# A change to a kernel

A Trainium2 kernel in raw Bass. Each change is traced through the code before it is run; then its result is given, and at the end why.

## The inputs

From the reference program:

~~~python
kernel_name = 'mk_gnn_resnorm_d2_gnn_r32_375d34'
~~~

The reference program's inputs, by name, type and shape:

~~~text
x: float32 [3125, 256]
src: int32 [53125]
dst: int32 [53125]
edge_weight: float32 [53125]
L0_gnn_W_self: float32 [3, 256, 256]
L0_gnn_W_neigh: float32 [3, 256, 256]
L0_gnn_bias: float32 [3, 256]
~~~

## The kernel

This version passes the check below. Parts that the changes do not touch are left out, as marked.

~~~python
from contextlib import ExitStack
import concourse.bass as bass
from concourse import mybir
ALU = mybir.AluOpType
ACT = mybir.ActivationFunctionType
AX = mybir.AxisListType
F32 = mybir.dt.float32
F16 = mybir.dt.float16
I32 = mybir.dt.int32
N = 3125
D = 256
E = 53125
LAYERS = 3
NP = 125
NT = N // NP
G5 = 5
NG = N // G5
GT = NG // NT
WIN = 128
ROWS = E // NP
KT = D // 128
LO = 2048.0
# ... lines 23 to 30 stand in the diff
EARLY_BANKS = 2
GW = 56
GS = 7
# ... lines 34 to 37 left out
HI_MAX = 60000.0
SLOTS = 3
def before(v, period, slots):
    if v >= slots:
        return v - slots
    last = (period - 1) - ((period - 1 - v) % slots)
    return last - period
def after(engine, sem, count):
    if isinstance(count, int) and count <= 0:
        return
    engine.wait_ge(sem, count)
class Steps:
    def __init__(self, engine, sem):
        self.engine, self.sem, self.base, self.start, self.k = engine, sem, 0, 0, 0
# ... lines 52 to 57 left out
    def __call__(self, instruction):
        instruction.then_inc(self.sem, 1)
        self.k += 1
        self.engine.wait_ge(self.sem, self.start + self.k)
    def done(self):
        self.base += self.k
        self.start, self.k = self.base, 0
def build(nc, x, pairs, dst, heads, ew, w_self, w_neigh, bias, bias_cols, out, feat_t, g_feat, g_matrix):
    with ExitStack() as ctx:
        def sb(name, shape, dt):
            return ctx.enter_context(nc.sbuf_tensor(name, shape, dt))
        def ps(name, shape):
# ... lines 70 to 76 stand in the diff
        hot = hot_mem[:, :].rearrange("p (r s n) -> p r s n", r=2, s=2)
        early = sb("early", [128, 2 * 1088], F16)
        feat_in = sb("feat_in", [128, SLOTS, D], F32)
        feat_out = sb("feat_out", [128, SLOTS, D], F32)
        wn = sb("wn", [128, KT, D], F32)
        ws = sb("ws", [128, KT, D], F32)
        ident = sb("ident", [128, 128], F32)
# ... lines 84 to 86 left out
        win_j = sb("win_j", [NP, WIN], F32)
        rest_t = sb("rest", [128, 2 * D], F32)
        h_sb = sb("h", [NP, 2, D], F32)
        rest = rest_t[0:NP, :].rearrange("p (r f) -> p r f", r=2)
        degree = sb("degree", [NP, NT], F32)
        inv_deg = sb("inv_deg", [NP, NT], F32)
        square = sb("square", [NP, D], F32)
        squares = sb("squares", [NP, D], F32)
        small = sb("small", [NP, 64], F32)
        general = sb("general", [1, 1], I32)
# ... lines 97 to 102 stand in the diff
        ramp_d = late[:, 768:768 + D]
        slot_no = early[0:GW, 2048:2048 + WIN]
        tmp, tmp_i = counts_mem[:, :].bitcast(F32), counts_mem[:, :].bitcast(I32)
        def area(base, k, n, view=tmp):
            return view[:, base:base + k * n].rearrange("p (k n) -> p k n", k=k)
        rows_a, rows_b = tmp_i[:, 0:ROWS], tmp_i[:, 512:512 + ROWS]
        heads_i, heads_f = tmp_i[:, 1024:1024 + ROWS], tmp[:, 1536:1536 + ROWS]
        junk = tmp[:, 2048:2048 + ROWS]
# ... lines 111 to 113 left out
        src, jd = area(5632, 5, WIN), area(6272, 5, WIN)
        va, vb, vc, vd = (area(7168 + 640 * q, 5, WIN) for q in range(4))
        f_dst, f_src = area(9728, 5, WIN), area(10368, 5, WIN)
# ... lines 117 to 122 stand in the diff
        win_v, win_q = work[0:GW, 712:712 + WIN], work[0:GW, 840:840 + WIN]
        factor = work[:, 712:712 + 2 * D].rearrange("p (q f) -> p q f", q=2)
        turned = work[:, 1224:1224 + 3 * GW].rearrange("p (q g) -> p q g", q=3)
        hot_j = work[:, 1392:1392 + 5 * GW].rearrange("p (g j) -> p g j", j=5)
# ... lines 127 to 129 left out
        agg = [ps(f"agg{q}", [128, 512]) for q in range(3)]
        own = [ps(f"own{q}", [128, 512]) for q in range(2)]
# ... lines 132 to 142 stand in the diff
        constants, pool_step = sem("constants"), sem("pool_step")
        rows_at, windows_at = sem("rows_at"), sem("windows_at")
        dve_step, keys_ok, keys_turned, act_step = sem("dve_step"), sem("keys_ok"), sem("keys_turned"), sem("act_step")
        keys_kept = sem("keys_kept")
        hot_ok, summed, kept = sem("hot_ok"), sem("summed"), sem("kept")
        xt_kept, feat_read = sem("xt_kept"), sem("feat_read")
        msg_ok, hi_ok, rest_ok, lo_ok = sem("msg_ok"), sem("hi_ok"), sem("rest_ok"), sem("lo_ok")
        range_seen = sem("range_seen")
        agg_ok, h_ok = sem("agg_ok"), sem("h_ok")
        h_turned, ht_kept = sem("h_turned"), sem("ht_kept")
        late_ok, edges_ok, edges_turned, factor_ok, scattered, w1_ok = (
            sem("late_ok"), sem("edges_ok"), sem("edges_turned"), sem("factor_ok"), sem("scattered"), sem("w1_ok"))
        xb_ok, var_ok, root_ok, mixed, out_ok = (
            sem("xb_ok"), sem("var_ok"), sem("root_ok"), sem("mixed"), sem("out_ok"))
        checks_ok, checked, general_ok, special_done = (
            sem("checks_ok"), sem("checked"), sem("general_ok"), sem("special_done"))
        own_read = sem("own_read")
        var2_ok, root2_ok, res_ok = sem("var2_ok"), sem("root2_ok"), sem("res_ok")
        x_tiles = x.rearrange("(r p b) f -> r p b f", r=G5, p=NP)
# ... lines 162 to 169 stand in the diff
        def nth(n, j, b):
# ... lines 171 to 176 stand in the diff
                body(j)
        def gen(base, n, view=tmp):
# ... lines 179 to 205 left out
        def _(sp):
            sp.dma_start(heads_i, heads.rearrange("(a r) -> a r", a=1).broadcast_to([NP, ROWS])
                         ).then_inc(heads_in, 16)
            sp.dma_start(bias_t[:, :, :], bias_cols).then_inc(bias_in, 16)
            sp.dma_start(wn[:, :, :], neigh_w[0]).then_inc(wn_in, 16)
# ... lines 211 to 233 stand in the diff
                for j in range(G5):
# ... lines 235 to 244 stand in the diff
        @block.gpsimd
        def _(pool):
            nc.gpsimd.memset(ident[:, :], 0.0).then_inc(pool_step, 1)
            nc.gpsimd.iota(thr_i, pattern=[[NG, 5]], base=0, channel_multiplier=G5).then_inc(constants, 1)
            nc.gpsimd.iota(ramp, pattern=[[1, NP], [0, CW]], base=0, channel_multiplier=0,
                           allow_small_or_imprecise_dtypes=True).then_inc(constants, 1)
            pool.wait_ge(pool_step, 1)
            nc.gpsimd.affine_select(out=ident[:, :], in_=ident[:, :], compare_op=ALU.not_equal, fill=1.0,
                                    base=0, pattern=[[-1, 128]], channel_multiplier=1).then_inc(constants, 1)
            nc.gpsimd.memset(squares[:, :], 0.0).then_inc(range_seen, 1)
            nc.gpsimd.memset(square[:, :], 0.0).then_inc(range_seen, 1)
# ... lines 256 to 262 left out
            for t in range(5):
                nc.gpsimd.indirect_dma_start(
                    out=win_flat[:, t, :], out_offset=None, in_=pairs,
                    in_offset=bass.IndirectOffsetOnAxis(ap=start_i[:, t:t + 1], axis=0),
                    bounds_check=E, oob_is_err=False).then_inc(win_in, 16)
            nc.gpsimd.indirect_dma_start(
# ... lines 269 to 286 stand in the diff
                           allow_small_or_imprecise_dtypes=True).then_inc(late_ok, 1)
            nc.gpsimd.iota(ramp_d, pattern=[[1, D]], base=0, channel_multiplier=0,
# ... lines 289 to 295 stand in the diff
                pool.wait_ge(res_ok, G5 * j + b + 1)
                pool.dma_start(out_tiles[j, :, b, :], res_sb[:, b % 2, :]).then_inc(out_stored[b % 2], 16)
            def add_bias(j):
                for b in range(G5):
                    q = b % SLOTS
                    pool.wait_ge(x_loaded[q], 16 * nth(0, j, b))
                    nc.gpsimd.tensor_tensor(feat_out[0:NP, q, :], feat_out[0:NP, q, :], bias_row,
# ... lines 303 to 308 stand in the diff
            pool.wait_ge(out_stored[1], 16 * 10)
            nc.gpsimd.memset(square[:, :], 0.0).then_inc(special_done, 1)
# ... lines 311 to 339 left out
        def _(pe):
            pe.wait_ge(constants, 3)
            pe.wait_ge(wn_in, 16)
            def first_messages(j):
                def message(j, b):
                    j, b = (j - 1, b + G5) if b < 0 else (j, b)
# ... lines 346 to 360 stand in the diff
                        message(j, b - 1)
                return message
# ... lines 363 to 367 left out
            pe.wait_ge(rest_ok, NT)
            pe.wait_ge(xt_kept, NT)
            for bank, keys in ((own, vc), (turn, vd)):
                for t in range(5):
                    to = bank[t // 4][:, WIN * (t % 4):WIN * (t % 4) + NP]
                    ins = nc.tensor.transpose(to, keys[:, t, :], ident[0:NP, 0:NP])
# ... lines 374 to 404 stand in the diff
                    after(pe, out_ok, t)
                    for k in range(KT):
                        ins = nc.tensor.matmul(mix[0:NP, 0:D], ut_sb[:, b % G5 % 2, k, :], w1[:, k, :],
                                               start=(k == 0), stop=(k == KT - 1))
                    ins.then_inc(mixed, 1)
                def turn_edges():
                    pe.wait_ge(edges_ok, 1)
                    for q, window in enumerate((win_w, win_s, win_j)):
# ... lines 413 to 425 stand in the diff
                        lagged = not (isinstance(j, int) and j == 0 and b == 0)
                        read, base = (own_read, 0) if layer == 2 else (h_ok, NT * layer)
                        after(pe, read, base + G5 * j + before(b, G5, 3) + 1)
                        if build:
# ... lines 430 to 461 stand in the diff
                        row(j, build=True)
                    pe.wait_ge(kept, NB_ROW * G5)
                    row(G5 - 1)
                elif layer == 1:
                    row(0)
                    with pe.Fori(1, 3) as j:
                        row(j)
                    row(3, edges=True, scattering=True)
# ... lines 470 to 488 stand in the diff
            aggregate(0)
            messages_of(1)
# ... lines 491 to 499 stand in the diff
                with pe.Fori(0, ROWS) as r:
                    pe.wait_ge(g_key_ok, r + 1)
                    nc.tensor.transpose(turn[0][0:NP, 0:NP], g_keys, ident[0:NP, 0:NP]).then_inc(g_keys_t, 1)
                pe.wait_ge(g_in, 32)
                banks = agg + own + turn + [mix]
                for layer in range(LAYERS):
# ... lines 506 to 514 left out
                    with pe.Fori(0, NT) as t:
# ... lines 516 to 528 left out
                        if layer == 2:
# ... lines 530 to 538 left out
                            ins.then_inc(g_prod, 1)
            if_general(pe, general_path)
        @block.scalar
        def _(act):
            act.dma_start(rows_a, dst[0:E].rearrange("(p n) -> p n", n=ROWS)).then_inc(rows_in, 16)
            act.dma_start(rows_b, dst[1:E + 1].rearrange("(p n) -> p n", n=ROWS)).then_inc(rows_in, 16)
            def hi_of(layer, j, b):
                nc.scalar.activation(messages[:, G5 * j + b, 0:D], msg[b % 4][0:NP, 0:D], ACT.Copy).then_inc(hi_ok, 1)
            def first_row(j):
                def hi(j, b):
                    j, b = (j - 1, b + G5) if b < 0 else (j, b)
# ... lines 550 to 565 stand in the diff
                first_row(j)
            hi(G5, -1)
            act.wait_ge(keys_turned, 1)
            for bank, keys in ((own, key_src), (turn, key_dst)):
                nc.scalar.activation(keys[:, 0:4 * NP].rearrange("p (t g) -> p t g", t=4),
                                     bank[0][:, :].rearrange("p (t g) -> p t g", g=WIN)[:, :, 0:NP],
                                     ACT.Copy).then_inc(keys_kept, 1)
# ... lines 573 to 584 stand in the diff
            def keep_h(layer, j, b):
# ... lines 586 to 592 stand in the diff
                ins.then_inc(ht_kept, 1)
                act.wait_ge(ht_kept, t + 1)
                act.dma_start(feat_t[layer + 1, G5 * j + b], feat_out[:, q, 0:KT * NP]
                              ).then_inc(feat_stored[q], 16)
            def keep_both(j):
                for b in range(G5):
                    if not (isinstance(j, int) and b == 0):
                        keep_counts(j + 1, b, range(EARLY_BANKS))
                        keep_h(0, j, b - 1)
                        keep_counts(j + 1, b, range(EARLY_BANKS, NB_TILE))
                    else:
                        keep_counts(j + 1, b, range(NB_TILE))
# ... lines 605 to 611 stand in the diff
                act.wait_ge(range_seen, 2 * NT * layer + 2)
                def row(j):
# ... lines 614 to 624 stand in the diff
            act.wait_ge(edges_turned, 1)
            nc.scalar.activation(turned, turn[1][:, 0:3 * GW].rearrange("p (q g) -> p q g", q=3),
# ... lines 627 to 629 left out
            act.wait_ge(scattered, GW)
            for k, bank in enumerate((mix, turn[1])):
                nc.scalar.activation(w1[:, k, :], bank[:, 0:D], ACT.Copy).then_inc(w1_ok, 1)
# ... lines 633 to 693 left out
        def _(dve):
# ... lines 695 to 701 left out
            for t in range(5):
                step(v.tensor_scalar(junk, heads_f, thr[:, t:t + 1], 0.0, ALU.is_lt, ALU.add,
                                     accum_out=cnt[:, t:t + 1]))
            step(v.tensor_scalar(head_row, cnt, 1.0, 0.0, ALU.subtract, ALU.max))
            v.tensor_copy(row_i, head_row).then_inc(rows_at, 1)
# ... lines 707 to 712 stand in the diff
                step(v.tensor_scalar(junk[:, 0:NP], found_f[:, t, :], thr[:, t:t + 1], 0.0, ALU.is_lt, ALU.add,
                                     accum_out=fine[:, t:t + 1]))
# ... lines 715 to 717 left out
            def split(layer, tile, b):
                dve.wait_ge(hi_ok, NT * layer + tile + 1)
                after(dve, lo_ok, NT * layer + tile - b + before(b, G5, 2) + 1)
                v.tensor_tensor(rest[:, b % 2, :], msg[b % 4][0:NP, 0:D], messages[:, tile, 0:D],
                                ALU.subtract).then_inc(rest_ok, 1)
# ... lines 723 to 734 stand in the diff
            for t in range(5):
# ... lines 736 to 781 stand in the diff
                step(v.tensor_scalar(agg_sb[:, b % 2, :], agg[b % 3][0:NP, D:2 * D], 1.0 / LO, None, ALU.mult))
                step(v.tensor_tensor(agg_sb[:, b % 2, :], agg_sb[:, b % 2, :], agg[b % 3][0:NP, 0:D], ALU.add))
# ... lines 784 to 836 left out
            for t in range(3 * G5, NT):
                if t == 3 * G5 + 1:
                    dve.wait_ge(act_step, 1)
                    for j in range(5):
                        ins = v.tensor_scalar(hot_j[:, :, j], turned[:, 2, :], float(j), None, ALU.is_equal)
                    step(ins)
                first = (t - 3 * G5 - 1) * GS
                if 0 <= first < GW:
                    for g in range(first, first + GS):
                        make_factor(g)
# ... lines 847 to 865 stand in the diff
                v.bn_aggr(small[:, at + 6:at + 8], small[:, at:at + 6]).then_inc(var, 1)
# ... lines 867 to 880 left out
            def row2(j):
# ... lines 882 to 884 left out
                for b in range(G5):
# ... lines 886 to 894 left out
                    v.tensor_scalar(z, z, small[:, 6:7], small[:, 9:10], ALU.subtract, ALU.mult).then_inc(h_ok, 1)
            row2(0)
            with dve.Fori(1, G5) as j:
# ... lines 898 to 903 stand in the diff
                one = Steps(dve, g_step)
                one(v.tensor_copy(g_c[:, 0:1], g_part))
# ... lines 906 to 1004 left out
    feat_t = nc.dram_tensor("feat_t", (LAYERS, NT, 128, KT * NP), F32, kind="Internal").ap()
# ... lines 1006 to 1009 left out
~~~

## The check

Each version is built for the chip and then run in the instruction-level simulator with its race detector on. The run must end, and the outputs must be finite and agree with the reference within bounds. A version can fail by a data race, a semaphore race, a deadlock, NaN or inf, wrong values, a read of memory that it has not written, or a refusal by the build. The simulator fills memory that was never written with NaN and refuses most reads of bytes that still belong to an earlier tile.

## Change 1, to the kernel above

~~~diff
--- before.py
+++ after.py
@@ -23,8 +23,9 @@
 CHUNKS = (7, 6, 6, 6)
 CW = max(CHUNKS)
 STARTS = [sum(CHUNKS[:c]) for c in range(len(CHUNKS))]
-GB = 4
-NB_TILE = -(-GT // GB)
+BANKS = (4, 3, 3, 3, 3, 3, 3, 3)
+BANK_STARTS = [sum(BANKS[:u]) for u in range(len(BANKS))]
+NB_TILE = len(BANKS)
 NB_ROW = G5 * NB_TILE
 NC_ROW = G5 * len(CHUNKS)
 HEAD = 8
@@ -70,7 +71,8 @@
             return ctx.enter_context(nc.psum_tensor(name, shape, F32))
         def sem(name):
             return ctx.enter_context(nc.semaphore(name))
-        counts_mem = sb("counts", [NP, NT * G5 * NG + 1], F16)
+        counts_mem_wide = sb("counts", [128, NT * G5 * NG + 1], F16)
+        counts_mem = counts_mem_wide[0:NP, :]
         counts = counts_mem[:, 0:NT * G5 * NG].rearrange("p (a g) -> p a g", g=NG)
         messages = sb("messages", [NP, NT, 2 * D], F16)
         hot_mem = sb("hot", [128, 4 * NP * CW], F16)
@@ -97,6 +99,8 @@
         ramp = early[:, 0:NP * CW].rearrange("p (v n) -> p v n", n=CW)
         key_src = early[:, NP * CW:NP * CW + NG]
         key_dst = early[:, NP * CW + NG:NP * CW + 2 * NG]
+        h_16 = h_sb[:, :, :].rearrange("p r f -> p (r f)").bitcast(F16)
+        slot_j, no_use = h_16[:, 0:G5 * WIN].rearrange("p (k n) -> p k n", k=G5), h_16[:, 768:768 + WIN]
         late = early[:, :].bitcast(F32)
         w1 = late[:, 0:KT * D].rearrange("p (k n) -> p k n", k=KT)
         bias_row = late[0:NP, KT * D:KT * D + D]
@@ -117,6 +121,9 @@
         thr_i, thr = tmp_i[:, 11008:11013], tmp[:, 11016:11021]
         cnt, fine, head_row = tmp[:, 11024:11029], tmp[:, 11032:11037], tmp[:, 11040:11045]
         row_i, start_i = tmp_i[:, 11048:11053], tmp_i[:, 11056:11061]
+        x_turned = area(11072, G5, KT * NP, counts_mem_wide[:, :].bitcast(F32))
+        rest_all = area(12352, NT, D)
+        lo_scale = tmp[:, 18752:18752 + D]
         work = hot_mem[:, :].bitcast(F32)
         same = hot_mem[0:GW, 0:NL * WIN].rearrange("p (i n) -> p i n", n=WIN)
         win_k, last = hot_mem[0:GW, 1152:1152 + LW], hot_mem[0:GW, 1288:1288 + LW]
@@ -132,11 +139,12 @@
         turn = [ps(f"turn{q}", [128, 512]) for q in range(2)]
         mix = ps("mix", [128, 512])
         built = [turn[1], mix]
-        msg = own + agg[0:2]
+        msg = [own[1], agg[0], own[0], agg[1]]
         rows_in, heads_in = sem("rows_in"), sem("heads_in")
         found_in, win_in, win_w_in = sem("found_in"), sem("win_in"), sem("win_w_in")
         bias_in, bias_row_in, wn_in, ws_in = sem("bias_in"), sem("bias_row_in"), sem("wn_in"), sem("ws_in")
-        feat_loaded = [sem(f"feat_loaded{q}") for q in range(SLOTS)]
+        feat_loaded = [sem(f"feat_loaded{q}") for q in range(G5)]
+        x_turned_stored = [sem(f"x_turned_stored{q}") for q in range(G5)]
         feat_stored = [sem(f"feat_stored{q}") for q in range(SLOTS)]
         x_loaded = [sem(f"x_loaded{q}") for q in range(SLOTS)]
         out_stored = [sem(f"out_stored{q}") for q in range(2)]
@@ -162,8 +170,10 @@
         out_tiles = out.rearrange("(r p b) f -> r p b f", r=G5, p=NP)
         self_w = w_self.rearrange("l (k p) n -> l p k n", p=128)
         neigh_w = w_neigh.rearrange("l (k p) n -> l p k n", p=128)
-        def in_slot(q):
-            return feat_in[:, q, 0:KT * NP].rearrange("p (k n) -> p k n", k=KT)
+        def wide_slot(q):
+            return feat_in[:, q, :] if q < SLOTS else feat_out[:, (2, 0)[q - SLOTS], :]
+        def halves(slot):
+            return slot[:, 0:KT * NP].rearrange("p (k n) -> p k n", k=KT)
         def out_slot(q):
             return feat_out[:, q, 0:KT * NP].rearrange("p (k n) -> p k n", k=KT)
         per_row = [len([b for b in range(G5) if b % SLOTS == q]) for q in range(SLOTS)]
@@ -171,6 +181,10 @@
             if b < 0:
                 j, b = j - 1, b + G5
             return per_row[b % SLOTS] * (G5 * n + j) + b // SLOTS + 1
+        def loaded(n, j, b):
+            if n % 2:
+                return per_row[b % SLOTS] * (G5 * (n // 2) + j) + b // SLOTS + 1 + G5 * ((n + 1) // 2)
+            return (per_row[b] * G5 * (n // 2) if b < SLOTS else 0) + G5 * ((n + 1) // 2) + j + 1
         def rows(engine, body):
             body(0)
             with engine.Fori(1, G5) as j:
@@ -211,23 +225,38 @@
             sp.dma_start(ws[:, :, :], self_w[0]).then_inc(ws_in, 16)
             def load_x(j):
                 for b in range(G5):
-                    after(sp, feat_read, G5 * j + before(b, G5, SLOTS) + 1)
-                    sp.dma_start(feat_in[0:NP, b % SLOTS, :], x_tiles[j, :, b, :]
-                                 ).then_inc(feat_loaded[b % SLOTS], 16)
+                    after(sp, feat_read, G5 * j + b - G5 + 1)
+                    sp.dma_start(wide_slot(b)[0:NP, :], x_tiles[j, :, b, :]).then_inc(feat_loaded[b], 16)
             for j in range(G5):
                 load_x(j)
-            def load_features(layer, n, fresh):
+            def load_features(layer, n):
                 def load(j):
-                    if fresh:
+                    if n == 1:
+                        for q in range(G5 if j == 0 else 0):
+                            sp.wait_ge(x_turned_stored[q], 16 * G5)
+                    elif n % 2 == 0:
                         for q in range(SLOTS):
-                            sp.wait_ge(feat_stored[q], 16 * per_row[q] * (G5 * layer + j + 1))
+                            sp.wait_ge(feat_stored[q], 16 * per_row[q] * (G5 * (layer - 1) + j + 1))
                     for b in range(G5):
-                        sp.wait_ge(feat_read, NT * n + G5 * j + before(b, G5, SLOTS) + 1)
-                        sp.dma_start(feat_in[:, b % SLOTS, 0:KT * NP], feat_t[layer, G5 * j + b]
-                                     ).then_inc(feat_loaded[b % SLOTS], 16)
+                        q, slot = b % SLOTS, feat_in[:, b % SLOTS, :]
+                        if n % 2 == 0:
+                            q, slot = b, wide_slot(b)
+                            if j > 0:
+                                sp.wait_ge(feat_read, NT * n + G5 * (j - 1) + b + 1)
+                            elif b < SLOTS:
+                                sp.wait_ge(feat_read, NT * n + before(b, G5, SLOTS) + 1)
+                            else:
+                                out_q = (2, 0)[b - SLOTS]
+                                sp.wait_ge(feat_stored[out_q], 16 * per_row[out_q] * G5 * layer)
+                        elif j == 0 and b < SLOTS:
+                            sp.wait_ge(feat_read, NT * n - G5 + b + 1)
+                        else:
+                            sp.wait_ge(feat_read, NT * n + G5 * j + before(b, G5, SLOTS) + 1)
+                        sp.dma_start(slot[:, 0:KT * NP], feat_t[layer, G5 * j + b]).then_inc(feat_loaded[q], 16)
                         if n == 5:
                             if j == 0 and b < SLOTS:
-                                sp.wait_ge(feat_stored[b], 16 * per_row[b] * G5 * LAYERS)
+                                sp.wait_ge(feat_read, NT * n)
+                                sp.wait_ge(feat_stored[b], 16 * per_row[b] * G5 * (LAYERS - 1))
                             after(sp, h_ok, 2 * NT + G5 * j + before(b, G5, SLOTS) + 1)
                             sp.dma_start(feat_out[0:NP, b % SLOTS, :], x_tiles[j, :, b, :]
                                          ).then_inc(x_loaded[b % SLOTS], 16)
@@ -235,10 +264,10 @@
                     load(j)
             for layer in range(LAYERS):
                 if layer:
-                    load_features(layer, 2 * layer, True)
+                    load_features(layer, 2 * layer)
                     sp.wait_ge(feat_read, 2 * NT * layer)
                     sp.dma_start(ws[:, :, :], self_w[layer]).then_inc(ws_in, 16)
-                load_features(layer, 2 * layer + 1, layer == 0)
+                load_features(layer, 2 * layer + 1)
                 if layer + 1 < LAYERS:
                     sp.wait_ge(feat_read if layer else msg_ok, NT * (2 * layer + 1))
                     sp.dma_start(wn[:, :, :], neigh_w[layer + 1]).then_inc(wn_in, 16)
@@ -269,18 +298,27 @@
                 out=win_w[:, :], out_offset=None, in_=ew.rearrange("(n a) -> n a", a=1),
                 in_offset=bass.IndirectOffsetOnAxis(ap=start_i[:, 0:1], axis=0),
                 bounds_check=E, oob_is_err=False).then_inc(win_w_in, 16)
+            def see_tile(layer, j, b):
+                at = 2 * (NT * layer + G5 * j + b)
+                pool.wait_ge(hi_ok, NT * layer + G5 * j + b + 1)
+                pool.wait_ge(range_seen, at + 2)
+                tile = messages[:, G5 * j + b, 0:D]
+                nc.gpsimd.tensor_tensor(square[:, :], tile, tile, ALU.mult).then_inc(range_seen, 1)
+                pool.wait_ge(range_seen, at + 3)
+                nc.gpsimd.tensor_tensor(squares[:, :], squares[:, :], square[:, :], ALU.add).then_inc(range_seen, 1)
             def see_range(layer):
                 def row(j):
                     for b in range(G5):
-                        at = 2 * (NT * layer + G5 * j + b)
-                        pool.wait_ge(hi_ok, NT * layer + G5 * j + b + 1)
-                        pool.wait_ge(range_seen, at + 2)
-                        tile = messages[:, G5 * j + b, 0:D]
-                        nc.gpsimd.tensor_tensor(square[:, :], tile, tile, ALU.mult).then_inc(range_seen, 1)
-                        pool.wait_ge(range_seen, at + 3)
-                        nc.gpsimd.tensor_tensor(squares[:, :], squares[:, :], square[:, :], ALU.add
-                                                ).then_inc(range_seen, 1)
+                        see_tile(layer, j, b)
                 rows(pool, row)
+            nc.gpsimd.memset(lo_scale, LO).then_inc(pool_step, 1)
+            pool.wait_ge(pool_step, 2)
+            def low(j):
+                for b in range(G5):
+                    pool.wait_ge(rest_ok, G5 * j + b + 1)
+                    nc.gpsimd.tensor_tensor(messages[:, G5 * j + b, D:2 * D], rest_all[:, G5 * j + b, :], lo_scale,
+                                            ALU.mult).then_inc(lo_ok, 1)
+            rows(pool, low)
             see_range(0)
             pool.wait_ge(hot_ok, NC_ROW * G5)
             nc.gpsimd.iota(slot_no, pattern=[[1, WIN]], base=1, channel_multiplier=0,
@@ -289,7 +327,6 @@
                            allow_small_or_imprecise_dtypes=True).then_inc(late_ok, 1)
             pool.dma_start(bias_row, bias[LAYERS - 1:LAYERS, :].broadcast_to([NP, D])).then_inc(bias_row_in, 16)
             see_range(1)
-            see_range(2)
             pool.wait_ge(bias_row_in, 16)
             def store_out(j, b):
                 j, b = (j - 1, b + G5) if b < 0 else (j, b)
@@ -303,6 +340,7 @@
                                             ALU.add).then_inc(xb_ok, 1)
                     if not (isinstance(j, int) and b == 0):
                         store_out(j, b - 1)
+                    see_tile(2, j, b)
             rows(pool, add_bias)
             store_out(G5, -1)
             pool.wait_ge(out_stored[0], 16 * 15)
@@ -346,15 +384,15 @@
                     pe.wait_ge(xt_kept, G5 * j + b + 1)
                     after(pe, rest_ok, G5 * j + before(b, G5, 4) + 1)
                     for k in range(KT):
-                        ins = nc.tensor.matmul(msg[b % 4][0:NP, 0:D], out_slot(b % SLOTS)[:, k, :],
+                        ins = nc.tensor.matmul(msg[b % 4][0:NP, 0:D], halves(x_turned[:, b, :])[:, k, :],
                                                wn[:, k, :], start=(k == 0), stop=(k == KT - 1))
                     ins.then_inc(msg_ok, 1)
                 for b in range(G5):
-                    pe.wait_ge(feat_loaded[b % SLOTS], 16 * nth(0, j, b))
+                    pe.wait_ge(feat_loaded[b], 16 * loaded(0, j, b))
                     after(pe, xt_kept, G5 * j + before(b, G5, 2) + 1)
                     for k in range(KT):
                         ins = nc.tensor.transpose(turn[b % 2][:, k * NP:(k + 1) * NP],
-                                                  feat_in[0:NP, b % SLOTS, k * 128:(k + 1) * 128],
+                                                  wide_slot(b)[0:NP, k * 128:(k + 1) * 128],
                                                   ident[0:NP, 0:NP])
                     ins.then_inc(feat_read, 1)
                     if not (isinstance(j, int) and b == 0):
@@ -374,31 +412,32 @@
             ins.then_inc(keys_turned, 1)
             pe.wait_ge(keys_kept, 4)
             def count(j, b, g):
-                u = b * NB_TILE + g // GB
+                k = max(k for k in range(NB_TILE) if BANK_STARTS[k] <= g)
+                u, at = b * NB_TILE + k, (g - BANK_STARTS[k]) * NP
                 if g in STARTS:
                     pe.wait_ge(hot_ok, NC_ROW * j + b * len(CHUNKS) + STARTS.index(g) + 1)
-                if g % GB == 0:
+                if at == 0:
                     after(pe, kept, NB_ROW * j + before(u, NB_ROW, 2) + 1)
                 c = max(c for c in range(len(CHUNKS)) if STARTS[c] <= g)
                 one = [hot[:, (b * len(CHUNKS) + c) % 2, q, 0:NP * CHUNKS[c]].rearrange(
                     "p (v n) -> p v n", n=CHUNKS[c])[:, :, g - STARTS[c]] for q in range(2)]
-                ins = nc.tensor.matmul(built[u % 2][0:NP, g % GB * NP:(g % GB + 1) * NP], one[0], one[1],
+                ins = nc.tensor.matmul(built[u % 2][0:NP, at:at + NP], one[0], one[1],
                                        start=True, stop=True)
-                if g % GB == GB - 1 or g == GT - 1:
+                if at == (BANKS[k] - 1) * NP:
                     ins.then_inc(summed, 1)
             for b in range(G5):
                 for g in range(GT):
                     count(0, b, g)
+            def turn_h(layer, j, b):
+                t = NT * layer + G5 * j + b
+                pe.wait_ge(h_ok, t + 1)
+                after(pe, ht_kept, t)
+                for k in range(KT):
+                    ins = nc.tensor.transpose(turn[0][:, k * NP:(k + 1) * NP],
+                                              h_sb[:, b % G5 % 2, k * 128:(k + 1) * 128], ident[0:NP, 0:NP])
+                ins.then_inc(h_turned, 1)
             def aggregate(layer):
                 n = 2 * layer + 1
-                def turn_h(j, b):
-                    t = NT * layer + G5 * j + b
-                    pe.wait_ge(h_ok, t + 1)
-                    after(pe, ht_kept, t)
-                    for k in range(KT):
-                        ins = nc.tensor.transpose(turn[0][:, k * NP:(k + 1) * NP],
-                                                  h_sb[:, b % G5 % 2, k * 128:(k + 1) * 128], ident[0:NP, 0:NP])
-                    ins.then_inc(h_turned, 1)
                 def mix_h(j, b):
                     t = G5 * j + b
                     pe.wait_ge(ht_kept, 2 * NT + t + 1)
@@ -413,13 +452,12 @@
                         ins = nc.tensor.transpose(turn[1][:, q * GW:(q + 1) * GW], window[0:GW, :],
                                                   ident[0:GW, 0:GW])
                     ins.then_inc(edges_turned, 1)
-                def scatter(groups):
-                    for g in groups:
-                        pe.wait_ge(factor_ok, g + 1)
-                        for k, bank in enumerate((mix, turn[1])):
-                            ins = nc.tensor.matmul(bank[:, 5 * g:5 * g + 5], factor[:, g % 2, k * 128:(k + 1) * 128],
-                                                   hot_j[:, g, :], start=True, stop=True)
-                        ins.then_inc(scattered, 1)
+                def scatter(g):
+                    pe.wait_ge(factor_ok, g + 1)
+                    for k, bank in enumerate((mix, turn[1])):
+                        ins = nc.tensor.matmul(bank[:, 5 * g:5 * g + 5], factor[:, g % 2, k * 128:(k + 1) * 128],
+                                               hot_j[:, g, :], start=True, stop=True)
+                    ins.then_inc(scattered, 1)
                 def row(j, build=False, edges=False, scattering=False):
                     for b in range(G5):
                         tile = NT * layer + G5 * j + b
@@ -430,32 +468,33 @@
                             pe.wait_ge(kept, NB_ROW * (j + 1))
                         g = 0
                         for q in range(NT):
+                            if not lagged and q in (0, 4):
+                                pe.wait_ge(lo_ok, NT * (layer + 1) - (3 if q == 0 else 0))
                             ins = nc.tensor.matmul(agg[b % 3][0:NP, :], counts[:, G5 * q + b, bass.ds(j * NP, NP)],
                                                    messages[:, q, :], start=(q == 0), stop=(q == NT - 1))
                             if q == NT - 1:
                                 ins.then_inc(agg_ok, 1)
                             if q == 6:
-                                pe.wait_ge(feat_loaded[b % SLOTS], 16 * nth(n, j, b))
+                                pe.wait_ge(feat_loaded[b % SLOTS], 16 * loaded(n, j, b))
                                 after(pe, read, base + G5 * j + before(b, G5, 2) + 1)
                                 for k in range(KT):
-                                    ins = nc.tensor.matmul(own[b % 2][0:NP, 0:D], in_slot(b % SLOTS)[:, k, :],
+                                    ins = nc.tensor.matmul(own[b % 2][0:NP, 0:D], halves(feat_in[:, b % SLOTS, :])[:, k, :],
                                                            ws[:, k, :], start=(k == 0), stop=(k == KT - 1))
                                 ins.then_inc(feat_read, 1)
                             if q == 12 and lagged:
-                                turn_h(j, b - 1)
+                                turn_h(layer, j, b - 1)
                             if q == 20 and layer == 2 and lagged:
                                 mix_h(j, b - 1)
                             if q == 16 and edges and b == 0:
                                 turn_edges()
-                            if q == 16 and scattering and not (j == 3 and b == 0):
+                            if scattering and q >= 10 and q % 2 == 0 and (q - 10) // 2 < GS and not (j == 3 and b == 0):
                                 first = (G5 * (j - 3) + b - 1) * GS
                                 if first < GW:
-                                    scatter(range(first, first + GS))
+                                    scatter(first + (q - 10) // 2)
                             while build and q >= HEAD and g * (NT - HEAD) < (q - HEAD + 1) * GT:
                                 count(j + 1, b, g)
                                 g += 1
                 pe.wait_ge(ws_in, 16 * (layer + 1))
-                pe.wait_ge(lo_ok, NT * (layer + 1))
                 if layer == 0:
                     row(0, build=True)
                     with pe.Fori(1, G5 - 1) as j:
@@ -470,19 +509,26 @@
                     row(4, scattering=True)
                 else:
                     rows(pe, row)
-                turn_h(G5, -1)
                 if layer == 2:
+                    pe.wait_ge(checks_ok, 1)
+                    nc.tensor.matmul(turn[1][0:1, 0:2], small[:, 45:46], small[:, 43:45], start=True, stop=True
+                                     ).then_inc(checked, 1)
+                    turn_h(2, G5, -1)
                     mix_h(G5, -1)
             def messages_of(layer):
                 n = 2 * layer
                 pe.wait_ge(wn_in, 16 * (layer + 1))
-                pe.wait_ge(h_ok, NT * layer)
                 def row(j):
+                    first = isinstance(j, int) and j == 0
                     for b in range(G5):
-                        pe.wait_ge(feat_loaded[b % SLOTS], 16 * nth(n, j, b))
+                        if first and b == 0:
+                            pe.wait_ge(h_ok, NT * layer - 1)
+                        if first and b == 2:
+                            turn_h(layer - 1, G5, -1)
+                        pe.wait_ge(feat_loaded[b], 16 * loaded(n, j, b))
                         after(pe, rest_ok, NT * layer + G5 * j + before(b, G5, 4) + 1)
                         for k in range(KT):
-                            ins = nc.tensor.matmul(msg[b % 4][0:NP, 0:D], in_slot(b % SLOTS)[:, k, :],
+                            ins = nc.tensor.matmul(msg[b % 4][0:NP, 0:D], halves(wide_slot(b))[:, k, :],
                                                    wn[:, k, :], start=(k == 0), stop=(k == KT - 1))
                         ins.then_inc(feat_read, 1)
                 rows(pe, row)
@@ -491,9 +537,6 @@
             aggregate(1)
             messages_of(2)
             pe.wait_ge(w1_ok, 2)
-            pe.wait_ge(checks_ok, 1)
-            nc.tensor.matmul(turn[1][0:1, 0:2], small[:, 45:46], small[:, 43:45], start=True, stop=True
-                             ).then_inc(checked, 1)
             aggregate(2)
             def general_path():
                 pe.wait_ge(g_const, 3)
@@ -550,16 +593,16 @@
                     act.wait_ge(msg_ok, G5 * j + b + 1)
                     hi_of(0, j, b)
                 for b in range(G5):
-                    tile, q = G5 * j + b, b % SLOTS
+                    tile = G5 * j + b
                     act.wait_ge(feat_read, tile + 1)
-                    after(act, feat_stored[q], 16 * (nth(0, j, b) - 1))
-                    after(act, msg_ok, G5 * j + before(b, G5, SLOTS) + 1)
-                    nc.scalar.activation(feat_out[:, q, 0:KT * NP], turn[b % 2][:, 0:KT * NP],
+                    after(act, x_turned_stored[b], 16 * j)
+                    after(act, msg_ok, tile - G5 + 1)
+                    nc.scalar.activation(x_turned[:, b, :], turn[b % 2][:, 0:KT * NP],
                                          ACT.Copy).then_inc(xt_kept, 1)
                     if not (isinstance(j, int) and b == 0):
                         hi(j, b - 1)
                     act.wait_ge(xt_kept, tile + 1)
-                    act.dma_start(feat_t[0, tile], feat_out[:, q, 0:KT * NP]).then_inc(feat_stored[q], 16)
+                    act.dma_start(feat_t[0, tile], x_turned[:, b, :]).then_inc(x_turned_stored[b], 16)
                 return hi
             hi = first_row(0)
             with act.Fori(1, G5) as j:
@@ -573,12 +616,15 @@
                 nc.scalar.activation(keys[:, 4 * NP:NG], bank[1][:, 0:NP], ACT.Copy).then_inc(keys_kept, 1)
             act.wait_ge(bias_in, 16)
             act.wait_ge(win_w_in, 16)
+            act.wait_ge(lo_ok, NT)
+            for b in range(G5):
+                act.wait_ge(x_turned_stored[b], 16 * G5)
             def keep_counts(j, b, units):
                 for u in units:
-                    m = min(GB, GT - u * GB)
+                    m = BANKS[u]
                     act.wait_ge(summed, NB_ROW * j + b * NB_TILE + u + 1)
-                    nc.scalar.activation(counts[:, :, bass.ds(j * NP + b * GT + u * GB, m)],
-                                         built[(b * NB_TILE + u) % 2][0:NP, 0:m * NP].rearrange(
+                    nc.scalar.activation(counts[:, :, bass.ds(j * NP + b * GT + BANK_STARTS[u], m)],
+                                         built[u % 2][0:NP, 0:m * NP].rearrange(
                                              "p (m k) -> p k m", m=m), ACT.Copy).then_inc(kept, 1)
             for b in range(G5):
                 keep_counts(0, b, range(NB_TILE))
@@ -586,7 +632,7 @@
                 j, b = (j - 1, b + G5) if b < 0 else (j, b)
                 q, t = b % SLOTS, NT * layer + G5 * j + b
                 act.wait_ge(h_turned, t + 1)
-                act.wait_ge(feat_stored[q], 16 * (nth(layer + 1, j, b) - 1))
+                after(act, feat_stored[q], 16 * (nth(layer, j, b) - 1))
                 for k in range(KT):
                     ins = nc.scalar.activation(out_slot(q)[:, k, :], turn[0][:, k * NP:(k + 1) * NP], ACT.Relu,
                                                bias=bias_t[:, layer, k:k + 1])
@@ -605,7 +651,7 @@
             keep_both(0)
             with act.Fori(1, G5 - 1) as j:
                 keep_both(j)
-            for b in range(G5 + 1):
+            for b in range(G5):
                 keep_h(0, G5 - 1, b - 1)
             def keep_hi(layer):
                 act.wait_ge(agg_ok, NT * layer)
@@ -614,11 +660,14 @@
                     for b in range(G5):
                         act.wait_ge(feat_read, 2 * NT * layer + G5 * j + b + 1)
                         hi_of(layer, j, b)
+                        if isinstance(j, int) and b == 1:
+                            keep_h(layer - 1, G5, -1)
                 rows(act, row)
             keep_hi(1)
             def keep_row(j):
                 for b in range(G5):
-                    keep_h(1, j, b)
+                    if not (isinstance(j, int) and j == 0 and b == 0):
+                        keep_h(1, j, b - 1)
             keep_row(0)
             with act.Fori(1, 3) as j:
                 keep_row(j)
@@ -707,6 +756,15 @@
             dve.wait_ge(rows_in, 32)
             step(v.tensor_tensor(junk, rows_a, rows_b, ALU.is_gt))
             step(v.tensor_reduce(small[:, 41:42], junk, AX.X, ALU.max))
+            def first_rest(j, b):
+                tile = G5 * j + b
+                dve.wait_ge(hi_ok, tile + 1)
+                v.tensor_tensor(rest_all[:, tile, :], msg[b % 4][0:NP, 0:D], messages[:, tile, 0:D],
+                                ALU.subtract).then_inc(rest_ok, 1)
+            def first_rests(j):
+                for b in range(G5):
+                    first_rest(j, b)
+            first_rests(0)
             dve.wait_ge(found_in, 80)
             step(v.tensor_copy(found_f, found_i))
             for t in range(5):
@@ -723,12 +781,14 @@
                 dve.wait_ge(rest_ok, NT * layer + tile + 1)
                 v.tensor_scalar(messages[:, tile, D:2 * D], rest[:, b % 2, :], LO, None, ALU.mult).then_inc(lo_ok, 1)
             def split_rows(layer):
-                dve.wait_ge(agg_ok, NT * layer) if layer else None
+                dve.wait_ge(agg_ok, NT * layer)
+                dve.wait_ge(h_ok, NT * layer)
                 def row(j):
                     for b in range(G5):
                         split(layer, G5 * j + b, b)
                 rows(dve, row)
-            split_rows(0)
+            with dve.Fori(1, G5 - 1) as j:
+                first_rests(j)
             dve.wait_ge(win_in, 80)
             step(v.tensor_copy(f_src, win[:, :, :, 1]))
             step(v.tensor_copy(f_dst, win[:, :, :, 0]))
@@ -736,46 +796,49 @@
                 step(v.tensor_scalar(jd[:, t, :], f_dst[:, t, :], thr[:, t:t + 1], None, ALU.subtract))
             step(v.tensor_scalar(va, jd, 0.0, None, ALU.is_ge))
             step(v.scalar_tensor_tensor(out=va, in0=jd, scalar=4.0, in1=va, op0=ALU.is_le, op1=ALU.mult))
+            first_rest(G5 - 1, 0)
             step(v.tensor_scalar(vb, f_src, 1.0 / NG, -0.4992, ALU.mult, ALU.add))
             step(v.tensor_scalar(vb, vb, MAGIC, None, ALU.add))
             step(v.tensor_scalar(vb, vb, MAGIC, None, ALU.subtract))
             step(v.scalar_tensor_tensor(out=src, in0=vb, scalar=-float(NG), in1=f_src, op0=ALU.mult, op1=ALU.add))
+            first_rest(G5 - 1, 1)
             step(v.tensor_scalar(vc, src, 1.0 / G5, -0.4, ALU.mult, ALU.add))
             step(v.tensor_scalar(vc, vc, MAGIC, None, ALU.add))
             step(v.tensor_scalar(vc, vc, MAGIC, None, ALU.subtract))
             step(v.scalar_tensor_tensor(out=vd, in0=vc, scalar=-float(G5), in1=src, op0=ALU.mult, op1=ALU.add))
+            for b in range(2, G5):
+                first_rest(G5 - 1, b)
             step(v.scalar_tensor_tensor(out=vd, in0=vd, scalar=5.0, in1=jd, op0=ALU.mult, op1=ALU.add))
             step(v.scalar_tensor_tensor(out=vd, in0=vb, scalar=25.0, in1=vd, op0=ALU.mult, op1=ALU.add))
             step(v.scalar_tensor_tensor(out=vd, in0=vd, scalar=1.0, in1=va, op0=ALU.add, op1=ALU.mult))
             v.tensor_scalar(vd, vd, 1.0, None, ALU.subtract).then_inc(keys_ok, 1)
-            for j in range(G5):
-                for t in range(5):
-                    step(v.tensor_scalar(junk[:, 0:WIN], jd[:, t, :], float(j), 0.0, ALU.is_equal, ALU.add,
-                                         accum_out=degree[:, G5 * t + j:G5 * t + j + 1]))
+            step(v.scalar_tensor_tensor(out=slot_j, in0=jd, scalar=1.0, in1=va, op0=ALU.add, op1=ALU.mult))
             step(v.tensor_copy(win_s[:, :], f_src[:, 0, :]))
-            step(v.scalar_tensor_tensor(out=win_j[:, :], in0=jd[:, 0, :], scalar=1.0, in1=va[:, 0, :],
-                                        op0=ALU.add, op1=ALU.mult))
-            step(v.tensor_scalar(win_j[:, :], win_j[:, :], 1.0, None, ALU.subtract))
-            step(v.tensor_scalar(inv_deg[:, :], degree[:, :], 1.0, None, ALU.max))
-            step(v.reciprocal(inv_deg[:, :], inv_deg[:, :]))
-            step(v.scalar_tensor_tensor(out=inv_deg[:, :], in0=degree[:, :], scalar=0.0, in1=inv_deg[:, :],
-                                        op0=ALU.is_gt, op1=ALU.mult))
-            step.done()
+            step(v.tensor_scalar(win_j[:, :], slot_j[:, 0, :], 1.0, None, ALU.subtract))
             dve.wait_ge(keys_kept, 4)
-            def make_hot(j, b):
+            def degree_of(t, j):
+                step(v.tensor_scalar(no_use, slot_j[:, t, :], float(j + 1), 0.0, ALU.is_equal, ALU.add,
+                                     accum_out=degree[:, G5 * t + j:G5 * t + j + 1]))
+            def make_hot(j, b, degrees=False):
                 for c, n in enumerate(CHUNKS):
                     w = b * len(CHUNKS) + c
-                    pb, pc = divmod(before(w, NC_ROW, 2), len(CHUNKS))
-                    last_bank = NB_TILE * pb + (STARTS[pc] + CHUNKS[pc] - 1) // GB
-                    after(dve, summed, NB_ROW * j + last_bank + 1)
+                    after(dve, summed, NB_ROW * j + 2 * (w - 2) + 2)
                     for q, keys in enumerate((key_src, key_dst)):
                         ins = v.tensor_tensor(
                             hot[:, w % 2, q, 0:NP * n].rearrange("p (v n) -> p v n", n=n), ramp[:, :, 0:n],
                             keys[:, bass.ds(j * NP + b * GT + STARTS[c], n)].unsqueeze(1).broadcast_to([128, NP, n]),
                             ALU.is_equal)
                     ins.then_inc(hot_ok, 1)
+                    if degrees:
+                        for i in range(c, G5, len(CHUNKS)):
+                            degree_of(b, i)
             for b in range(G5):
-                make_hot(0, b)
+                make_hot(0, b, degrees=True)
+            step(v.tensor_scalar(inv_deg[:, :], degree[:, :], 1.0, None, ALU.max))
+            step(v.reciprocal(inv_deg[:, :], inv_deg[:, :]))
+            step(v.scalar_tensor_tensor(out=inv_deg[:, :], in0=degree[:, :], scalar=0.0, in1=inv_deg[:, :],
+                                        op0=ALU.is_gt, op1=ALU.mult))
+            step.done()
             def make_h(layer, j, b):
                 t = NT * layer + G5 * j + b
                 dve.wait_ge(agg_ok, t + 1)
@@ -847,19 +910,6 @@
                 make_h(1, t // G5, t % G5).then_inc(h_ok, 1)
             step.done()
             split_rows(2)
-            dve.wait_ge(range_seen, 2 * NT * LAYERS + 2)
-            step(v.tensor_reduce(small[:, 42:43], squares[:, :], AX.X, ALU.add))
-            step(v.tensor_scalar(small[:, 42:43], small[:, 42:43], HI_MAX * HI_MAX, None, ALU.is_lt))
-            step(v.scalar_tensor_tensor(out=small[:, 43:44], in0=small[:, 41:42], scalar=1.0,
-                                        in1=small[:, 42:43], op0=ALU.add, op1=ALU.subtract))
-            step(v.tensor_reduce(small[:, 44:45], degree[:, :], AX.X, ALU.add))
-            v.memset(small[:, 45:46], 1.0).then_inc(checks_ok, 1)
-            dve.wait_ge(checked, 1)
-            step(v.tensor_scalar(small[0:1, 46:47], turn[1][0:1, 1:2], float(E), None, ALU.not_equal))
-            step(v.tensor_scalar(small[0:1, 47:48], turn[1][0:1, 0:1], 0.0, None, ALU.is_gt))
-            step(v.tensor_tensor(small[0:1, 46:47], small[0:1, 46:47], small[0:1, 47:48], ALU.max))
-            v.tensor_copy(general[0:1, 0:1], small[0:1, 46:47]).then_inc(general_ok, 1)
-            step.done()
             def norm(value, at, t, var, root):
                 step(v.bn_stats(small[:, at:at + 6], value))
                 v.memset(small[:, 60:61], 0.0)
@@ -898,6 +948,18 @@
                 row2(j)
             step.base, step.k = step.base + 5 * 7 * G5 - 2, 0
             step.start = step.base
+            dve.wait_ge(range_seen, 2 * NT * LAYERS + 2)
+            step(v.tensor_reduce(small[:, 42:43], squares[:, :], AX.X, ALU.add))
+            step(v.tensor_scalar(small[:, 42:43], small[:, 42:43], HI_MAX * HI_MAX, None, ALU.is_lt))
+            step(v.scalar_tensor_tensor(out=small[:, 43:44], in0=small[:, 41:42], scalar=1.0,
+                                        in1=small[:, 42:43], op0=ALU.add, op1=ALU.subtract))
+            step(v.tensor_reduce(small[:, 44:45], degree[:, :], AX.X, ALU.add))
+            v.memset(small[:, 45:46], 1.0).then_inc(checks_ok, 1)
+            dve.wait_ge(checked, 1)
+            step(v.tensor_scalar(small[0:1, 46:47], turn[1][0:1, 1:2], float(E), None, ALU.not_equal))
+            step(v.tensor_scalar(small[0:1, 47:48], turn[1][0:1, 0:1], 0.0, None, ALU.is_gt))
+            step(v.tensor_tensor(small[0:1, 46:47], small[0:1, 46:47], small[0:1, 47:48], ALU.max))
+            v.tensor_copy(general[0:1, 0:1], small[0:1, 46:47]).then_inc(general_ok, 1)
             finish(G5, -1)
             def general_path():
                 dve.wait_ge(g_const, 3)
~~~

### Trace

1. The diff in order.
- Constants: `GB` gives way to `BANKS` (4 then seven 3s), `NB_TILE` 8, `NB_ROW` 40.
- Memory: `counts` becomes 128 partitions wide; new views `slot_j`, `no_use` (on `h_sb`), `x_turned`, `rest_all`, `lo_scale` (on `counts`).
- `msg` is reordered; `feat_loaded` grows to five; `x_turned_stored` is new.
- `wide_slot`, `halves`, `loaded` replace `in_slot`. SP: `load_x`, `load_features`.
- Pool: `see_tile`, `low`, and layer 2's range check inside `add_bias`.
- PE: first messages, `count`, `turn_h`, `scatter`, split `lo_ok` waits, late `checks_ok` matmul.
- ACT: first row, `keep_counts`, lagged `keep_h`.
- DVE: `first_rest`, degrees inside `make_hot`, range checks after `row2`.

2. Space. `counts` holds 25·5·625+1 = 78126 fp16, or 39063 fp32 words. `x_turned` is 11072..12322, `rest_all` 12352..18752, `lo_scale` 18752..19008; the printed scratch ends at 11061. `h_16` has 1024 elements: `slot_j` 0..640, `no_use` 768..896. All fit without overlap. Widening from 125 to 128 partitions adds no per-partition bytes.

3. Does `keep_counts` overwrite live scratch? Before its first write ACT has `act.wait_ge(lo_ok, NT)` and all five `x_turned_stored` at 80. `lo_ok` 25 means Pool finished reading `rest_all` and `lo_scale`; each rest follows its message matmul, which read `x_turned`. `jd`, `va`, `f_src` are last read by stepped DVE instructions before `make_hot`, and a count needs `hot_ok`. The degrees now read `slot_j` in `h_sb`, not scratch. That closes.

4. Degree values. `slot_j` is (jd+1)·va, hence 0 or 1..5, exact in fp16; `float(j + 1)` selects the same edges as before. c=0 handles i=0 and 4, c=1..3 the rest: five per tile. The accumulator target `degree` stays fp32. `make_h` writes `h_sb` only after these steps on the same engine.

5. Banks. Starts are 0,4,7,10,13,16,19,22, and the widest is 500 of 512 columns. Chunk 7 ends with bank 1, and each 6 is two banks. So chunk w ends at count 2w+2, and `2 * (w - 2) + 2` is exactly the slot's previous user. For j=1, w=0 it gives 38, the end of chunk 18 of row 0. Eight is even, so ACT's `built[u % 2]` matches PE's `built[u % 2]`.

6. Can the interleave deadlock? At q=12 PE has issued groups 0..5: bank 0 complete, bank 1 open. `turn_h` then waits for `h_ok` and the older `ht_kept`, not for bank 1. ACT takes banks 0 and 1, then `keep_h`. Group 10 needs bank 1 kept, which precedes that `keep_h` on ACT. Chunk 2 needs group 6, where the old code needed group 7, so DVE's dependence is no stronger. No cycle.

7. PSUM reuse at a layer edge. The last aggregate tile uses `own[0]`, `agg[1]`; tile 23 uses `own[1]`, `agg[0]`. Messages b=0 and b=1 use `own[1]`, `agg[0]` after `h_ok` NT·layer−1; b=2 and b=3 follow `turn_h`, which waits for NT·layer. Going back, aggregate tile 0 writes `agg[0]` after `lo_ok` NT·(layer+1)−3, so tile 21, the last user of `msg[1]`, has been split. Its q=0..3 read messages 0..3; the full wait stands at q=4, before `own[0]` at q=6. The Trainium skill warns that two engines in one bank and quadrant collide; these waits keep them apart.

8. Is `lo_ok` a semaphore race, now with Pool and DVE incrementing? Pool does 1..25. DVE's first increment follows `dve.wait_ge(agg_ok, NT * layer)`, beyond PE's waits for 22 and 25 and ACT's for 25. The wait sets are ordered.

9. `loaded`. For n=2, b=0, j=0: per_row 2·5 + 5 + 0 + 1 = 16; earlier loads on slot 0 are 5 for x and 10 for n=1, so it is the 16th. For n=1, b=3: 0+1+1+5 = 7, after x and b=0. Correct. For even n, `before(0,5,3)` is −2, giving NT·n−1: tile 23 was slot 0's last reader. b=3 and b=4 land in `feat_out[2]` and `feat_out[0]` after those slots' stores are all in; the outstanding tile 24 uses slot 1, so no clash. Row 4 needs tile 24's store, and PE turns it at row 0, b=2, needing only loads 0 and 1. ACT's matching `keep_h` follows hi b=1. It closes.

10. Layer 0 prologue. Row 0's rests precede `dve.wait_ge(found_in, 80)`, and `rows_at` was sent earlier, so Pool's gathers do not depend on later rests. Rows 1..3 and the five of row 4 bring `rest_ok` to 25 in tile order before `keys_ok`. Pool reaches `low` after its gathers and waits for `pool_step` 2 after writing `lo_scale`. `x_turned` is rewritten after its store (16·j) and message (tile−4). Closed; lines 256 to 262 are not visible.

11. Last layer. Pool's `see_tile(2, 4, 4)` follows `store_out(4, 3)`, which needs the finish of tile 23; PE mixes that in tile 24. DVE then waits for `range_seen` 152 = 2+150, sends `checks_ok`, and PE, idle at that wait, does the matmul in `turn[1]`, free since `w1_ok`. `finish(G5, -1)` comes afterwards and needs the subsequent `turn_h` and `mix_h`. `step.start` is set before the moved checks, and the earlier `done` after layer 1 remains. Pool's final memset of `square` is ordered through `res_ok`, sent after DVE saw 152.

12. x into `feat_out` at n=5 waits for `feat_read` 125 and `feat_stored` of two layers, so messages held in slots 2 and 0 are consumed. ACT's `keep_row` lags one tile: after row 2 it has kept (2,3), then waits for `edges_turned`. PE's `turn_h` of (2,4) needs only the 14 kept earlier in that layer, then edges follow at q=16. Lines 627 to 629 must call the later rows; the printed change is consistent with `keep_row(3)` starting at (2,4).

13. Scatter spreads seven groups over q=10..22. The factors of tile t are made after `make_h` of t−1, whose `agg_ok` PE has already given. Closed.

14. No fault follows. The riskiest access is the early write of `agg[0]` and `own[1]` across layers, closed by `NT * (layer + 1) - (3 if q == 0 else 0)` and `h_ok` NT·layer−1. Residual risk lies in unseen lines that might still use removed names. The forecast is a pass.

Verdict before the run: it passes the check (chance of passing: 77 in 100).

### Result

The version passed the check.

## Why change 1 passed

A near version failed with a data race:

~~~text
RaceCondition: Single-core race (core 0)
WRITE(rest) without proper synchronization with prior op READ(rest) which is DVE instruction #611, but this WRITE is only synchronized with DVE instructions through #610.
Prior Instruction I-9780 : DVE TensorScalarPtr wait:S[h_turned]>=48 out=[dt.float32@h_set:[[512, 125], [1, 256]]] in=[dt.float32@rest_set:[[512, 125], [1, 256]], dt.float32@inv_deg_set+24:[[25, 125], [1, 1]], dt.float32@own0_set:[[512, 125], [1, 256]]] op0=AluOpType.mult reverse0=False op1=AluOpType.add reverse1=False apply_transpose=False is_tensor_scalar_addr=False is_scalar_tensor_tensor=True is_tensor_tensor_scan=False negate_second_output=False  update:S[h_ok]++1
[cut]
~~~

From that version to this one:

~~~diff
--- before.py
+++ after.py
@@ -783,4 +783,5 @@
             def split_rows(layer):
                 dve.wait_ge(agg_ok, NT * layer)
+                dve.wait_ge(h_ok, NT * layer)
                 def row(j):
                     for b in range(G5):
~~~

The change lets PE begin a layer's messages one tile earlier. The old `pe.wait_ge(h_ok, NT * layer)` becomes `pe.wait_ge(h_ok, NT * layer - 1)`. The most exposed memory is the two-slot scratch `rest`.

The message names the prior read: a DVE instruction waiting for `h_turned` 48, with `inv_deg` at +24 and `own0`, incrementing `h_ok`. That fits `make_h` of layer 1's tile 24, which reads `rest` slot 0. The conflicting write is named only as `WRITE(rest)`. It is likely the first `split(2, 0, 0)`, which writes `rest[:, 0, :]`.

In the old kernel that split's `hi_ok` wait carried the full `h_ok` 50 through PE's message and ACT's copy. After the change, tile 0's `hi_ok` carries only 49. `agg_ok` 50 does not help, because it precedes the read. The added `dve.wait_ge(h_ok, NT * layer)` waits for 50, the read's own increment. The near version lacks only that line and is synchronised "through #610" when #611 is needed.

The rule comes from the message: program order on DVE does not satisfy the checker. The Trainium skill's VectorE page likewise denies that the drain protects a same-engine read after write, but it states nothing measured for this write after read.

On a chip. No chip run of this version is shown, and a pass in the simulator leaves that open.

The trace in hindsight. The forecast was right, but its reasons only partly cover the real risk. Step 7 followed the relaxed `h_ok` through the PSUM banks, and its banks and counts recompute correctly. The trace never asks what the relaxed wait had protected in `rest`, and never quotes `dve.wait_ge(h_ok, NT * layer)`. Step 8 quotes only its neighbour on `agg_ok`, which cannot order the read. Step 14 named a PSUM access as riskiest; the near run shows `rest` was the exposed one.

Steps 10 and 12 leaned on left-out lines (256 to 262, 627 to 629). The pass settles for the checker the doubt in step 14 about removed names.

To carry over. When a wait on one engine is relaxed so that work starts a tile earlier, list every buffer that wait ordered transitively, same-engine scratch on other queues included, and find the wait that now covers the last tile's read.
